# A change to a kernel

A Trainium2 kernel in raw Bass. Each change is traced through the code before it is run; then its result is given, and at the end why.

## The inputs

From the reference program:

~~~python
kernel_name = 'mk_prb_d2_jaxref_r8_2dc23b'
~~~

The reference program's inputs, by name, type and shape:

~~~text
L0_attn_x: float32 [4, 1024, 128]
L0_attn_Wq: float32 [128, 128]
L0_attn_bq: float32 [128]
L0_attn_Wkv: float32 [16, 128]
L0_attn_bkv: float32 [16]
L0_attn_Wo: float32 [128, 128]
L0_attn_bo: float32 [128]
L0_ffn_q_w: float32 [1024, 128]
L0_ffn_k_w: float32 [1024, 128]
L0_ffn_v_w: float32 [64, 128, 128]
L0_ffn_o_w: float32 [64, 128, 128]
L0_ffn_sel_v_w: float32 [64, 128]
L0_ffn_sel_o_w: float32 [64, 128]
L0_ffn_route_scale: float32 [1]
L1_attn_Wq: float32 [128, 128]
L1_attn_bq: float32 [128]
L1_attn_Wk: float32 [128, 128]
L1_attn_bk: float32 [128]
L1_attn_Wv: float32 [128, 128]
L1_attn_bv: float32 [128]
L1_attn_Wo: float32 [128, 128]
L1_attn_bo: float32 [128]
L1_attn_proj: float32 [16, 64, 8]
L1_ffn_gate_w: float32 [128, 8]
L1_ffn_gate_b: float32 [8]
L1_ffn_w1: float32 [8, 128, 512]
L1_ffn_b1: float32 [8, 512]
L1_ffn_w2: float32 [8, 512, 128]
L1_ffn_b2: float32 [8, 128]
L1_ffn_ws1: float32 [128, 512]
L1_ffn_bs1: float32 [512]
L1_ffn_ws2: float32 [512, 128]
L1_ffn_bs2: float32 [128]
~~~

## The kernel

This version passes the check below. Parts that the changes do not touch are left out, as marked.

~~~python
from contextlib import ExitStack
import numpy as np
import concourse.bass as bass
from concourse import mybir
ALU = mybir.AluOpType
ACT = mybir.ActivationFunctionType
AX = mybir.AxisListType
F32 = mybir.dt.float32
BF16 = mybir.dt.bfloat16
F32R = mybir.dt.float32r
P = 128
B, T, D = 4, 1024, 128
# ... lines 13 to 19 stand in the diff
HF, JF = 16, 64
FT = HF * JF // P
DN = float(HD) ** -0.25
RATIO = float(JF) ** -0.5
EPS_FEAT, EPS_DEN, LN_EPS = 1e-4, 1e-2, 1e-5
EM, HID = 8, 512
HT = HID // P
def spread(ap, n):
    return ap.unsqueeze(len(ap.shape)).to_broadcast([*ap.shape, n])
# ... lines 29 to 37 left out
        self.tiles, self.taken, self.home, self.n = tiles, [None] * len(tiles), {}, 0
# ... lines 39 to 41 left out
        before, self.taken[k] = self.taken[k], (sem, count)
        self.home[what] = self.tiles[k]
        return self.tiles[k], before
def upper(eng, hi, src):
    return eng.tensor_copy(hi.bitcast(F32R), src)
def lower(eng, lo, src, hi):
    return eng.tensor_tensor(lo.bitcast(F32R), src, hi, ALU.subtract)
def both(pair, cols=slice(None)):
# ... lines 50 to 55 left out
class Memory:
    def __init__(self, nc, ctx, tag, whole=None):
        self.nc, self.ctx, self.tag, self.whole = nc, ctx, tag, whole or ctx
    def sbuf(self, name, shape, dt=F32):
        return self.ctx.enter_context(self.nc.sbuf_tensor(f"{self.tag}_{name}", shape, dt))
    def psum(self, name, shape):
        return self.ctx.enter_context(self.nc.psum_tensor(f"{self.tag}_{name}", shape, F32))
    def sems(self, names):
        return [self.whole.enter_context(self.nc.semaphore(f"{self.tag}_{n}")) for n in names.split()]
# ... lines 65 to 67 left out
        last = v.bn_stats(bn[:, t, :], x[:, t, :])
# ... lines 69 to 87 left out
def top2(v, chain, p, tmp, order):
# ... lines 89 to 97 left out
    chain(v.scalar_tensor_tensor(out=q, in0=sel, scalar=-3.0e38, in1=p, op0=ALU.mult, op1=ALU.add))
    choose(q, tmp["second"])
    chain(v.tensor_tensor(q, c, spread(m, 8), ALU.is_equal))
    return sel, q
def prepare0(nc, whole, a, x, xnT, ident, order, w):
# ... lines 103 to 118 stand in the diff
            "xnT_made logits_made keys_made v32_made gates_exp k_kept k_step ks_ready gate_step")
        n_loads = 9
        with nc.Block() as block:
            @block.sync
            def _(sp):
                sp.dma_start(x[:, :, :], a["x"].rearrange("(t p) d -> p t d", p=P)).then_inc(x_loaded, 16)
# ... lines 125 to 131 stand in the diff
                ):
                    sp.dma_start(dst, src).then_inc(w_loaded, 16)
            @block.gpsimd
            def _(pool):
                pool.memset(ident[:, :], 0.0).then_inc(eye_zeroed, 1)
                pool.wait_ge(eye_zeroed, 1)
                pool.affine_select(out=ident[:, :], in_=ident[:, :], compare_op=ALU.not_equal, fill=1.0,
                                   base=0, pattern=[[-1, P]], channel_multiplier=1).then_inc(eye_ready, 1)
            @block.tensor
            def _(pe):
                pe.wait_ge(w_loaded, 16 * n_loads)
                pe.wait_ge(eye_ready, 1)
# ... lines 144 to 146 left out
                def turn(q):
                    pe.wait_ge(xn_ready, q + 1)
                    if q >= 2:
                        pe.wait_ge(xnT_made, q - 1)
                    for j in range(4):
                        last = pe.transpose(turned[q % 2][:, j * P:(j + 1) * P], xn[q % 2][:, j, :], ident[:, :])
                    last.then_inc(turned_made, 1)
                def project(q):
                    xq = xnT[:, q * 512:(q + 1) * 512]
# ... lines 156 to 158 left out
                    for j in range(4):
                        last = pe.matmul(logits[:, j, 0:160], xq[:, j * P:(j + 1) * P], selv[:, :], start=True, stop=True)
# ... lines 161 to 169 stand in the diff
                    project(2 * b)
                    project(2 * b + 1)
            @block.scalar
            def _(act):
# ... lines 174 to 178 left out
                def keep_turned(q):
                    act.wait_ge(turned_made, q + 1)
                    act.activation(xnT[:, q * 512:(q + 1) * 512], turned[q % 2][:, :], ACT.Copy).then_inc(xnT_made, 1)
                def sigmoid_exps_and_keys(q):
                    act.wait_ge(v32_made, q + 1)
                    act.activation(w["gate"][:, 4 * q:4 * q + 4, :], logits[:, :, 0:128], ACT.Exp,
                                   scale=-1.0).then_inc(gates_exp, 1)
# ... lines 186 to 195 stand in the diff
                    sigmoid_exps_and_keys(2 * b)
                    sigmoid_exps_and_keys(2 * b + 1)
            @block.vector
            def _(v):
                ln, ks, gs = Chain(v, ln_step), Chain(v, k_step), Chain(v, gate_step)
# ... lines 201 to 205 left out
                def normalise(q):
                    if q >= 2:
                        v.wait_ge(turned_made, q - 1)
                    for j in range(4):
                        t = 4 * q + j
                        last = v.tensor_scalar(xn[q % 2][:, j, :], x[:, t, :], st["mean"][:, t:t + 1],
                                               st["rstd"][:, t:t + 1], ALU.subtract, ALU.mult)
                    last.then_inc(xn_ready, 1)
                def keep_values(q):
                    v.wait_ge(logits_made, q + 1)
                    v.tensor_tensor(w["v32"][:, 4 * q:4 * q + 4, :], logits[:, :, 128:160],
# ... lines 217 to 227 stand in the diff
                    flat = w["gate"][:, b * TPB:(b + 1) * TPB, :].rearrange("p t (g e) -> p (t g) e", e=8)
                    gs(v.tensor_scalar(prob, flat, 1.0, None, ALU.add))
                    gs(v.reciprocal(prob, prob))
                    one, other = top2(v, gs, prob, tmp, order[:, :])
                    gs(v.tensor_tensor(one, one, other, ALU.add))
# ... lines 233 to 246 left out
                    split_keys(2 * b + 1)
                gates(B - 1)
# ... lines 249 to 263 stand in the diff
        prob = [m.sbuf(f"prob{k}", [P, T]) for k in range(2)]
        den = [m.sbuf(f"den{k}", [P, TPB]) for k in range(2)]
        probT = [m.sbuf(f"probT{k}", [P, TPB, 2 * P]) for k in range(2)]
        ctxT = [m.sbuf(f"ctxT{k}", [PS, 2, 2 * P]) for k in range(2)]
        rden, go = m.sbuf("rden", [P, 2]), m.sbuf("go", [P, TPB, ES])
        expA = [m.sbuf(f"expA{k}", [P, T]) for k in range(2)]
        sumsT, wq = qf[:, 0:512], qf[:, 512:512 + P]
# ... lines 271 to 278 stand in the diff
         peaks_turned, q_shifted, values_made, values_gated, v_step, v_ready) = m.sems(
            "y_made y_upper y_ready q_made q_kept q_step q_split peaks_made peaks_taken cut_step peaks_cut "
            "peaks_turned q_shifted values_made values_gated v_step v_ready")
        (scores_made, largest_found, probs_made, probs_turned, probT_kept, ctx_made, ctx_upper, ctx_ready, rden_made,
         go_ready, outputs_made, outputs_gated, o_step, x_added) = m.sems(
            "scores_made largest_found probs_made probs_turned probT_kept ctx_made ctx_upper ctx_ready rden_made "
            "go_ready outputs_made outputs_gated o_step x_added")
        scT_made, exps_made, sums_made, sums_kept, sums_turned, o_kept = m.sems(
            "scT_made exps_made sums_made sums_kept sums_turned o_kept")
        steps = range(N0)
# ... lines 289 to 295 stand in the diff
                        pe.wait_ge(*before)
                    return tile
                def make_y(n):
# ... lines 299 to 301 left out
                    pe.wait_ge(x_ready, n // HS + 1)
# ... lines 303 to 307 left out
                def queries(n):
                    if n not in steps:
                        return
                    pe.wait_ge(wq_ready, n + 1)
                    pe.wait_ge(x_ready, n // HS + 1)
# ... lines 313 to 317 left out
                def peak_scores(n, t, hh):
                    if n not in steps:
                        return
                    b = n // HS
                    if t == 0 and hh == 0:
# ... lines 323 to 330 stand in the diff
                        return
                    if t == 0:
                        pe.wait_ge(wv_ready, n + 1)
                        pe.wait_ge(x_ready, n // HS + 1)
                    ps = claim(("values", n, t), values_gated, TPB * n + t + 1)
                    for c in range(2):
                        last = matmul3(pe, ps[:, c * 512:(c + 1) * 512],
                                       both(xs[n // HS % 2], slice(t * P, (t + 1) * P)),
                                       both(wvs, slice(c * 512, (c + 1) * 512)))
                    last.then_inc(values_made, 1)
                def turn_peaks(n):
# ... lines 342 to 351 stand in the diff
                        return
                    if t == 0:
                        pe.wait_ge(y_ready, n + 1)
                    ps = claim(("scores", n, t), probs_made, TPB * n + t + 1)
# ... lines 356 to 359 left out
                def turn(n, t):
                    if n not in steps:
                        return
                    pe.wait_ge(probs_made, TPB * n + t + 1)
                    ps = claim(("probT", n, t), probT_kept, TPB * n + t + 1)
                    for c in range(TPB):
                        last = pe.transpose(ps[:, c * P:(c + 1) * P], prob[t % 2][:, c * P:(c + 1) * P], ident[:, :])
                    last.then_inc(probs_turned, 1)
# ... lines 368 to 379 left out
                def outputs(n, t):
                    if n not in steps:
                        return
                    if t == 0:
                        pe.wait_ge(wo_ready, n + 1)
# ... lines 385 to 391 left out
                def scores_by_key(n, k, hh):
                    if n not in steps:
                        return
                    b = n // HS
                    if k == 0 and hh == 0:
# ... lines 397 to 404 stand in the diff
                        return
                    if k == 0 and n:
                        pe.wait_ge(sums_kept, n)
                    pe.wait_ge(exps_made, 16 * n + 2 * k + 2)
                    for hh in range(2):
# ... lines 410 to 422 left out
                for i in range(-1, N0 + 1):
# ... lines 424 to 431 left out
                    turn(i, 0)
                    scores(i, 1)
                    peak_scores(n, 0, 0)
                    peak_scores(n, 0, 1)
                    sum_by_key(i, 0)
# ... lines 437 to 444 stand in the diff
                        if r in (2, 4, 6):
                            weigh(i, r // 2 - 1)
# ... lines 447 to 458 left out
                    weigh(i, 3)
                    turn_sums(i)
# ... lines 461 to 486 stand in the diff
                def lower_x(n):
                    if n not in steps or n % HS:
                        return
                    b = n // HS
                    pool.wait_ge(x_upper, b + 1)
                    lower(pool, xs[b % 2][:, 1, :], xnT[:, b * T:(b + 1) * T], xs[b % 2][:, 0, :]).then_inc(x_ready, 1)
                def lower_wq(n):
# ... lines 494 to 496 left out
                    lower(pool, wqs[:, 1, :], wq, wqs[:, 0, :]).then_inc(wq_ready, 1)
                def lower_wv(n):
# ... lines 499 to 510 stand in the diff
                    pool.wait_ge(qk_upper, n + 1)
                    lower(pool, qk[:, 1, :], w["qk"][:, n % HS, :], qk[:, 0, :]).then_inc(qk_ready, 1)
                def sum_values(n, t):
# ... lines 514 to 520 left out
                    pool.tensor_tensor(vs[n % 2][:, t, :], vprod[:, 0:P], vprod[:, P:2 * P], ALU.add).then_inc(v_ready, 1)
                def sum_outputs(n, t):
# ... lines 523 to 530 left out
                    pool.tensor_tensor(xt, xt, op[:, 0:P], ALU.add).then_inc(x_added, 1)
                for i in range(-1, N0 + 1):
                    n = i + 1
                    lower_wq(n)
                    lower_x(n)
                    lower_wv(n)
# ... lines 537 to 545 stand in the diff
                            sum_outputs(i, r + 1)
                            sum_values(n, r + 3)
# ... lines 548 to 551 left out
            def _(act):
                act.wait_ge(bq_ready, 1)
                def keep_y(n):
# ... lines 555 to 559 left out
                    act.activation(yT[:, 0, :].bitcast(F32R), ring.home["y", n][:, :], ACT.Copy,
                                   scale=SW_SCALE).then_inc(y_upper, 1)
                def keep_queries(n):
                    if n not in steps:
                        return
# ... lines 565 to 580 stand in the diff
                    k = TPB * n + t
# ... lines 582 to 584 left out
                    act.activation(prob[t % 2][:, :], ring.home["scores", n, t][:, :], ACT.Exp, bias=neg[t % 2][:, :],
                                   accum_out=den[n % 2][:, t:t + 1]).then_inc(probs_made, 1)
                def keep_turned(n, t):
# ... lines 588 to 593 left out
                    act.activation(probT[g % 2][:, :, (t % 2) * P:(t % 2 + 1) * P],
                                   ring.home["probT", n, t][:, :].rearrange("p (c q) -> p c q", c=TPB),
                                   ACT.Copy).then_inc(probT_kept, 1)
                def keep_ctx(n, g):
# ... lines 598 to 602 left out
                    act.activation(ctxT[g % 2][:, 0, :].bitcast(F32R), ctx_ps[:, 0:2 * P], ACT.Copy).then_inc(ctx_upper, 1)
                def exps(n, k, hh):
# ... lines 605 to 610 left out
                    act.activation(expA[hh][:, :], ring.home["scT", n, k, hh][:, :], ACT.Exp).then_inc(exps_made, 1)
                def keep_sums(n):
# ... lines 613 to 615 left out
                    act.wait_ge(q_split, min(n + 2, N0))
                    act.activation(sumsT[:, :], sums[:, :], ACT.Copy).then_inc(sums_kept, 1)
# ... lines 618 to 628 left out
                for i in range(-1, N0 + 1):
# ... lines 630 to 636 left out
                    for r in range(1, TPB):
# ... lines 638 to 641 left out
                            softmax(i, r + 1)
# ... lines 643 to 655 stand in the diff
                def upper_x(n):
                    if n not in steps or n % HS:
                        return
                    b = n // HS
                    if b >= 2:
                        v.wait_ge(scores_made, TPB * HS * (b - 1))
                    upper(v, xs[b % 2][:, 0, :], xnT[:, b * T:(b + 1) * T]).then_inc(x_upper, 1)
                def upper_wq(n):
                    if n not in steps:
                        return
                    v.wait_ge(wq_loaded, 16 * (n + 1))
                    if n:
                        v.wait_ge(q_made, n)
                    upper(v, wqs[:, 0, :], wq).then_inc(wq_upper, 1)
                def upper_wv(n):
                    if n not in steps:
                        return
# ... lines 673 to 686 stand in the diff
                    if n:
                        v.wait_ge(y_made, n)
                    upper(v, qk[:, 0, :], w["qk"][:, n % HS, :]).then_inc(qk_upper, 1)
                def split_queries(n):
                    if n not in steps:
                        return
# ... lines 693 to 702 stand in the diff
                        return
                    v.wait_ge(peaks_made, 16 * n + 2 * t + hh + 1)
                    v.tensor_reduce(peaks[:, t, hh:hh + 1], ring.home["peaks", n, t, hh][:, :], AX.X, ALU.max)\
                        .then_inc(peaks_taken, 1)
                def gate_values(n, t):
# ... lines 708 to 714 left out
                    v.tensor_tensor(vprod[:, :].rearrange("p (e d) -> p e d", e=ES),
                                    ring.home["values", n, t][:, :].rearrange("p (e d) -> p e d", e=ES),
                                    spread(gate, P), ALU.mult).then_inc(values_gated, 1)
                def cut_peaks(n):
                    if n not in steps:
                        return
                    v.wait_ge(peaks_taken, 16 * (n + 1))
# ... lines 722 to 732 stand in the diff
                    k = TPB * n + t
# ... lines 734 to 736 left out
                    v.tensor_reduce(neg[t % 2][:, :], ring.home["scores", n, t][:, :], AX.X, ALU.max, negate=True)\
                        .then_inc(largest_found, 1)
                def output_gates(n, g):
# ... lines 740 to 745 left out
                    v.tensor_tensor(go[:, 2 * g:2 * g + 2, :],
                                    w["gate"][:, b * TPB + 2 * g:b * TPB + 2 * g + 2, (h + HS) * ES:(h + HS + 1) * ES],
                                    spread(rden[:, :], ES), ALU.mult).then_inc(go_ready, 1)
                def lower_ctx(n, g):
# ... lines 750 to 752 left out
                    lower(v, ctxT[g % 2][:, 1, :], ctx_ps[:, 0:2 * P], ctxT[g % 2][:, 0, :]).then_inc(ctx_ready, 1)
                def gate_outputs(n, t):
# ... lines 755 to 761 left out
                    v.tensor_tensor(oprod[t % 2][:, :].rearrange("p (e d) -> p e d", e=ES),
                                    ring.home["outputs", n, t][:, :].rearrange("p (e d) -> p e d", e=ES),
                                    spread(go[:, t, :], P), ALU.mult).then_inc(outputs_gated, 1)
                def lower_y(n):
# ... lines 766 to 768 left out
                    v.scalar_tensor_tensor(out=yT[:, 1, :].bitcast(F32R), in0=ring.home["y", n][:, :], scalar=SW_SCALE,
                                           in1=yT[:, 0, :], op0=ALU.mult, op1=ALU.subtract).then_inc(y_ready, 1)
                for i in range(-1, N0 + 1):
# ... lines 772 to 776 left out
                    upper_qk(n)
# ... lines 778 to 784 stand in the diff
                    take_peaks(n, 0, 1)
# ... lines 786 to 791 stand in the diff
                            output_gates(i, r // 2 - 1)
# ... lines 793 to 798 left out
                            gate_outputs(i, 4)
# ... lines 800 to 805 stand in the diff
    with ExitStack() as ctx:
        m = Memory(nc, ctx, "c0", whole)
        half = T // H0
        wo, bo, ones = m.sbuf("wo", [P, D]), m.sbuf("bo", [1, D]), m.sbuf("ones", [1, P])
        rden = m.sbuf("rden", [P, TPB, H0])
# ... lines 811 to 813 left out
        loaded, ones_ready, rden_made, o_divided, o_turned, oT_kept, out_made, x_added = m.sems(
            "loaded ones_ready rden_made o_divided o_turned oT_kept out_made x_added")
        with nc.Block() as block:
            @block.sync
            def _(sp):
                sp.dma_start(wo[:, :], a["wo"]).then_inc(loaded, 16)
                sp.dma_start(bo[:, :], a["bo"].unsqueeze(0)).then_inc(loaded, 16)
            @block.vector
            def _(v):
                v.memset(ones[:, :], 1.0).then_inc(ones_ready, 1)
                for b in range(B):
                    tiles = w["o_all"][:, b * TPB:(b + 1) * TPB, :, :]
                    v.reciprocal(rden[:, :, :], tiles[:, :, :, HD]).then_inc(rden_made, 1)
# ... lines 827 to 829 left out
                    for side in range(2):
                        rows = slice(side * half, (side + 1) * half)
# ... lines 832 to 839 left out
                    v.tensor_tensor(xt, xt, out[:, :, :], ALU.add).then_inc(x_added, 1)
# ... lines 841 to 869 left out
def prepare1(nc, whole, a, x, xnT, ident, order, w):
    with ExitStack() as ctx:
# ... lines 872 to 879 left out
        logits = m.psum("logits", [P, 4, EM])
        (loaded, w_loaded, w1_upper, ln_step, var_ready, root_ready, xn_ready, turned_made, xnT_made, logits_made,
         lg_kept, mix_step, lg_ready, exps_made) = m.sems(
            "loaded w_loaded w1_upper ln_step var_ready root_ready xn_ready turned_made xnT_made logits_made "
            "lg_kept mix_step lg_ready exps_made")
        with nc.Block() as block:
            @block.sync
            def _(sp):
                sp.dma_start(gw[:, :], a["gate_w"]).then_inc(loaded, 16)
                sp.dma_start(gb[:, :], a["gate_b"].partition_broadcast(P)).then_inc(loaded, 16)
# ... lines 890 to 892 left out
                ):
                    sp.dma_start(dst, src).then_inc(w_loaded, 16)
# ... lines 895 to 897 left out
            def _(pe):
                pe.wait_ge(loaded, 32)
                def turn(q):
                    pe.wait_ge(xn_ready, q + 1)
                    if q >= 2:
                        pe.wait_ge(xnT_made, q - 1)
                    for j in range(4):
                        last = pe.transpose(turned[q % 2][:, j * P:(j + 1) * P], xn[q % 2][:, j, :], ident[:, :])
                    last.then_inc(turned_made, 1)
                def route(q):
# ... lines 908 to 920 left out
            def _(act):
                act.wait_ge(var_ready, 1)
                act.activation(st["rstd"][:, :], st["va"][:, :], ACT.Sqrt).then_inc(root_ready, 1)
                for q in range(2 * B):
                    act.wait_ge(turned_made, q + 1)
                    act.activation(xnT[:, q * 512:(q + 1) * 512], turned[q % 2][:, :], ACT.Copy).then_inc(xnT_made, 1)
# ... lines 927 to 933 left out
            def _(v):
# ... lines 935 to 947 left out
                def keep_logits(q):
                    v.wait_ge(logits_made, q + 1)
                    v.tensor_tensor(lg[:, 4 * q:4 * q + 4, :], logits[:, :, :],
                                    gb[:, :].unsqueeze(1).to_broadcast([P, 4, EM]), ALU.add).then_inc(lg_kept, 1)
# ... lines 952 to 957 left out
                upper(v, w["w1"][:, 0, :, :], w1[:, :, :]).then_inc(w1_upper, 1)
                v.wait_ge(lg_kept, 2 * B)
                one, other = top2(v, ch, lg[:, :, :], tmp, order[:, :])
                ch(v.tensor_tensor(one, one, other, ALU.add))
                v.tensor_tensor(lg[:, :, :], lg[:, :, :], spread(tmp["first"], 8), ALU.subtract).then_inc(lg_ready, 1)
# ... lines 963 to 968 left out
def main1(nc, whole, a, x, xnT, ident, w):
    with ExitStack() as ctx:
        m = Memory(nc, ctx, "m1", whole)
        wqT, wkT, wvT, woT = (m.sbuf(n, [D, D]) for n in ("wqT", "wkT", "wvT", "woT"))
        bqk, bv, bo = m.sbuf("bqk", [P, 2]), m.sbuf("bv", [P, D]), m.sbuf("bo", [1, D])
# ... lines 974 to 991 left out
        ring = Ring([m.psum(f"ring{k}", [P, T]) for k in range(3)])
# ... lines 993 to 1009 left out
        with nc.Block() as block:
# ... lines 1011 to 1019 left out
            def _(pe):
                pe.wait_ge(loaded, 16 * n_loads)
                pe.wait_ge(consts_ready, 1)
                def claim(what, sem, count):
                    tile, before = ring.take(what, sem, count)
                    if before:
                        pe.wait_ge(*before)
                    return tile
# ... lines 1028 to 1138 left out
                def bias(b, blk):
# ... lines 1140 to 1257 left out
            def _(v):
# ... lines 1259 to 1264 left out
                qchain, ochain = Chain(v, q_step), Chain(v, o_step)
# ... lines 1266 to 1394 left out
            def _(act):
# ... lines 1396 to 1403 left out
                def keep(b, side):
# ... lines 1405 to 1412 left out
                    col = 1 - side
                    act.activation(kT[:, :], ring.home["kq", j][:, :], ACT.Identity, bias=bqk[:, col:col + 1],
                                   scale=DN).then_inc(kT_kept, 1)
# ... lines 1416 to 1452 left out
                def gelu(b, blk, e, k):
# ... lines 1454 to 1457 left out
                    for c in range(2):
                        last = act.activation(hT[j % 2][:, 2 * k + c, :],
                                              ring.home["hid", 2 * j + k][:, c * 512:(c + 1) * 512], ACT.Gelu,
                                              bias=b1[:, e, 2 * k + c:2 * k + c + 1])
                    last.then_inc(gelu_done, 1)
                def keep_combine(b, blk):
# ... lines 1464 to 1467 left out
                    act.activation(cT[:, :], ring.home["c", u][0:EM + 1, 0:512], ACT.Copy).then_inc(cT_kept, 1)
                def keep_biases(b, blk):
# ... lines 1470 to 1473 left out
                    act.activation(biased[:, :, :], ring.home["bias", u][:, 0:512].rearrange("p (t d) -> p t d", t=4),
                                   ACT.Copy).then_inc(biased_made, 1)
# ... lines 1476 to 1559 left out
            def _(pool):
                pool.wait_ge(consts_ready, 1)
                def lower_x(b, blk):
                    u = 2 * b + blk
                    pool.wait_ge(x_upper, u + 1)
                    lower(pool, xhalf[:, 1, :], xnT[:, u * 512:(u + 1) * 512], xhalf[:, 0, :]).then_inc(x_split, 1)
                def square(b, side):
# ... lines 1567 to 1570 left out
                    pool.tensor_tensor(k2[:, :], kT[:, :], kT[:, :], ALU.mult).then_inc(k2_made, 1)
                def take_off(b, t):
# ... lines 1573 to 1578 left out
                    pool.tensor_tensor(kp[t % 2][:, :].rearrange("p (h j) -> p h j", h=HF),
                                       dd[:, t, :].rearrange("p (h j) -> p h j", h=HF),
                                       spread(shift[:, t, :], JF), ALU.subtract).then_inc(k_off, 1)
                def add_mixed(b, blk, e):
# ... lines 1583 to 1585 left out
                    pool.tensor_tensor(xt, xt, mixed[j % 2][:, :, :], ALU.add).then_inc(x_mixed, 1)
                    pool.wait_ge(x_mixed, j + 1)
                def add_biases(b, blk):
# ... lines 1589 to 1591 left out
                    pool.tensor_tensor(xt, xt, biased[:, :, :], ALU.add).then_inc(bias_added, 1)
                    pool.wait_ge(bias_added, u + 1)
                def add_attn(b, u):
                    xt = x[:, b * TPB + 4 * u:b * TPB + 4 * u + 4, :].rearrange("p t d -> p (t d)")
                    pool.wait_ge(out_kept, 2 * b + u + 1)
                    pool.tensor_tensor(xt, xt, attn[:, :], ALU.add).then_inc(attn_added, 1)
# ... lines 1598 to 1627 left out
def build(nc, a):
    with ExitStack() as whole:
        keep = Memory(nc, whole, "k").sbuf
        x, xnT = keep("x", [P, NT, D]), keep("xnT", [P, B * T])
        ident, order = keep("ident", [P, P]), keep("order", [P, 8])
        with ExitStack() as l0:
# ... lines 1634 to 1640 stand in the diff
                "o_all": keep0("o_all", [P, NT, H0, HD + 1]),
            }
            prepare0(nc, whole, a, x, xnT, ident, order, w)
            main0(nc, whole, a, x, xnT, ident, w)
# ... lines 1645 to 1652 left out
        with nc.semaphore("stored") as stored, nc.Block() as block:
            @block.sync
            def _(sp):
                sp.dma_start(a["out"].rearrange("(t p) d -> p t d", p=P), x[:, :, :]).then_inc(stored, 16)
                sp.wait_ge(stored, 16)
def layout(i):
    f = np.float32
# ... lines 1660 to 1685 stand in the diff
        half[h * HD:(h + 1) * HD, h] = 0.5
    for hh in range(2):
        vmask[hh * JF:(hh + 1) * JF, hh * HD:(hh + 1) * HD] = 1
        vmask[hh * JF:(hh + 1) * JF, 16 + hh] = 1
    selv = np.concatenate([get["L0_ffn_sel_v_w"].T, get["L0_ffn_sel_o_w"].T, wkv[HD:].T,
                           np.zeros((D, 32 - HD), f)], axis=1)
    bv = np.concatenate([bkv[HD:], np.ones(1, f), np.zeros(32 - HD - 1, f)])
# ... lines 1693 to 1719 left out
~~~

## The check

Each version is built for the chip and then run in the instruction-level simulator with its race detector on. The run must end, and the outputs must be finite and agree with the reference within bounds. A version can fail by a data race, a semaphore race, a deadlock, NaN or inf, wrong values, a read of memory that it has not written, or a refusal by the build. The simulator fills memory that was never written with NaN and refuses most reads of bytes that still belong to an earlier tile.

## Change 1, to the kernel above

~~~diff
--- before.py
+++ after.py
@@ -13,7 +13,6 @@
 NT = B * T // P
 TPB = T // P
 H0, HD = 16, 8
-SPLIT = 6
 HS, ES, PS = 8, 8, 128
 N0 = B * HS
 SW_SCALE = PS ** -0.5
@@ -103,16 +102,16 @@
     with ExitStack() as ctx:
         m = Memory(nc, ctx, "p0", whole)
         qw, kw = m.sbuf("qw", [P, HS, D]), m.sbuf("kw", [P, HS, D])
-        selv, wk = m.sbuf("selv", [D, 160]), m.sbuf("wk", [D, 2, P])
-        bv, bk, route = m.sbuf("bv", [P, 32]), m.sbuf("bk", [P, 2]), m.sbuf("route", [P, 1])
+        selv, wk = m.sbuf("selv", [D, 160]), m.sbuf("wk", [D, P])
+        bv, bk, route = m.sbuf("bv", [P, 32]), m.sbuf("bk", [P, 1]), m.sbuf("route", [P, 1])
         st = norm_memory(m)
         xn = [m.sbuf(f"xn{g}", [P, 4, D]) for g in range(2)]
-        kf, kh = m.sbuf("kf", [P, 2, 512]), m.sbuf("kh", [P, 2, 512], BF16)
+        kf = m.sbuf("kf", [P, 512])
         tmp = {n: m.sbuf(f"t2_{n}", [P, 128, 8])[:, :, :] for n in ("sel", "c", "q")} | {
             n: m.sbuf(f"t2_{n}", [P, 128])[:, :] for n in ("m", "first", "second")}
         prob = m.sbuf("t2_prob", [P, 128, 8])[:, :, :]
         turned = [m.psum(f"turned{g}", [P, 512]) for g in range(2)]
-        logits, keys, qk_ps = m.psum("logits", [P, 4, 256]), m.psum("keys", [P, 2, 512]), m.psum("qk", [P, HS, P])
+        logits, keys, qk_ps = m.psum("logits", [P, 4, 256]), m.psum("keys", [P, 512]), m.psum("qk", [P, HS, P])
         (x_loaded, w_loaded, eye_zeroed, eye_ready, ln_step, var_ready, root_ready, qk_made, xn_ready, turned_made,
          xnT_made, logits_made, keys_made, v32_made, gates_exp, k_kept, k_step, ks_ready, gate_step) = m.sems(
             "x_loaded w_loaded eye_zeroed eye_ready ln_step var_ready root_ready qk_made xn_ready turned_made "
@@ -125,7 +124,7 @@
                 for dst, src in (
                     (qw[:, :, :], a["q_w"].rearrange("(h p) d -> p h d", p=PS)),
                     (kw[:, :, :], a["k_w"].rearrange("(h p) d -> p h d", p=PS)),
-                    (selv[:, :], a["selv"]), (wk[:, :, :], a["wk"]),
+                    (selv[:, :], a["selv"]), (wk[:, :], a["wk"]),
                     (bv[:, :], a["bv"].partition_broadcast(P)), (bk[:, :], a["bk"]),
                     (route[:, :], a["route"].partition_broadcast(P)),
                     (order[:, :], a["order"].partition_broadcast(P)), (w["split"][:, :], a["split"]),
@@ -161,9 +160,7 @@
                     last.then_inc(logits_made, 1)
                     if q:
                         pe.wait_ge(k_kept, q)
-                    for hh in range(2):
-                        last = pe.matmul(keys[:, hh, :], wk[:, hh, :], xq, start=True, stop=True)
-                    last.then_inc(keys_made, 1)
+                    pe.matmul(keys[:, :], wk[:, :], xq, start=True, stop=True).then_inc(keys_made, 1)
                 for b in range(B):
                     turn(2 * b)
                     turn(2 * b + 1)
@@ -186,10 +183,7 @@
                     act.wait_ge(keys_made, q + 1)
                     if q:
                         act.wait_ge(ks_ready, q)
-                    for hh in range(2):
-                        act.activation(kf[:, hh, :], keys[:, hh, :], ACT.Identity, bias=bk[:, hh:hh + 1])
-                        last = act.activation(kh[:, hh, :], keys[:, hh, :], ACT.Identity, bias=bk[:, hh:hh + 1])
-                    last.then_inc(k_kept, 1)
+                    act.activation(kf[:, :], keys[:, :], ACT.Identity, bias=bk[:, :]).then_inc(k_kept, 1)
                 for b in range(B):
                     keep_turned(2 * b)
                     keep_turned(2 * b + 1)
@@ -217,11 +211,9 @@
                                     bv[:, :].unsqueeze(1).to_broadcast([P, 4, 32]), ALU.add).then_inc(v32_made, 1)
                 def split_keys(q):
                     v.wait_ge(k_kept, q + 1)
-                    ks(v.scalar_tensor_tensor(out=kf[:, :, :], in0=kh[:, :, :], scalar=w["split"][:, 2:3],
-                                              in1=kf[:, :, :], op0=ALU.mult, op1=ALU.add))
-                    ks(v.tensor_copy(kh[:, :, :], kf[:, :, :]))
-                    v.scalar_tensor_tensor(out=w["ks"][:, :, q * 512:(q + 1) * 512], in0=kh[:, :, :],
-                                           scalar=w["split"][:, 3:4], in1=kf[:, :, :],
+                    kq = w["ks"][:, q * 512:(q + 1) * 512]
+                    ks(upper(v, kq, kf[:, :]))
+                    v.scalar_tensor_tensor(out=kq.bitcast(F32R), in0=kq, scalar=w["split"][:, 1:2], in1=kf[:, :],
                                            op0=ALU.mult, op1=ALU.add).then_inc(ks_ready, 1)
                 def gates(b):
                     v.wait_ge(gates_exp, 2 * b + 2)
@@ -249,15 +241,15 @@
 def main0(nc, whole, a, x, xnT, ident, w):
     with ExitStack() as ctx:
         m = Memory(nc, ctx, "m0", whole)
-        bq, identb = m.sbuf("bq", [P, H0 // 2]), m.sbuf("identb", [P, P], BF16)
+        bq = m.sbuf("bq", [P, H0 // 2])
         wqs, qk = m.sbuf("wqs", [D, 2, P]), m.sbuf("qk", [D, 2, D])
-        wv, wo = m.sbuf("wv", [D, ES * PS]), m.sbuf("wo", [PS, ES * D])
+        wraw = m.sbuf("wraw", [D, ES * PS])
         wvs, wos = m.sbuf("wvs", [D, 2, ES * PS]), m.sbuf("wos", [PS, 2, ES * D])
         xs = [m.sbuf(f"xs{k}", [D, 2, T]) for k in range(2)]
-        qf, qh = m.sbuf("qf", [P, T]), m.sbuf("qh", [P, T], BF16)
-        qs = [m.sbuf(f"qs{k}", [P, T], BF16) for k in range(2)]
+        qf = m.sbuf("qf", [P, T])
+        qs = [m.sbuf(f"qs{k}", [P, T]) for k in range(2)]
         peaks, mrest = m.sbuf("peaks", [P, TPB, 2]), m.sbuf("mrest", [P, TPB, 2])
-        mparts = m.sbuf("mparts", [P, TPB, 2, 3], BF16)
+        mparts = m.sbuf("mparts", [P, TPB, 2, 2])
         vs = [m.sbuf(f"vs{k}", [P, TPB, PS]) for k in range(2)]
         yT = m.sbuf("yT", [D, 2, T])
         neg = [m.sbuf(f"neg{k}", [P, 1]) for k in range(2)]
@@ -271,8 +263,8 @@
         vprod, oprod = m.sbuf("vprod", [P, ES * P]), [m.sbuf(f"oprod{k}", [P, ES * P]) for k in range(2)]
         sums, ctx_ps = m.psum("sums", [P, 512]), m.psum("ctx", [P, 512])
         ring = Ring([m.psum(f"ring{k}", [P, T]) for k in range(3)])
-        (bq_loaded, eye_ready, bq_ready, wq_loaded, wv_loaded, wo_loaded) = m.sems(
-            "bq_loaded eye_ready bq_ready wq_loaded wv_loaded wo_loaded")
+        bq_loaded, bq_ready, wq_loaded, wv_loaded, wo_loaded = m.sems(
+            "bq_loaded bq_ready wq_loaded wv_loaded wo_loaded")
         x_upper, wq_upper, wv_upper, wo_upper, qk_upper, x_ready, wq_ready, wv_ready, wo_ready, qk_ready = m.sems(
             "x_upper wq_upper wv_upper wo_upper qk_upper x_ready wq_ready wv_ready wo_ready qk_ready")
         (y_made, y_upper, y_ready, q_made, q_kept, q_step, q_split, peaks_made, peaks_taken, cut_step, peaks_cut,
@@ -289,7 +281,6 @@
         with nc.Block() as block:
             @block.tensor
             def _(pe):
-                pe.wait_ge(eye_ready, 1)
                 def claim(what, sem, count):
                     tile, before = ring.take(what, sem, count)
                     if before:
@@ -323,8 +314,10 @@
                         pe.wait_ge(q_split, n + 1)
                     ps = claim(("peaks", n, t, hh), peaks_taken, 16 * n + 2 * t + hh + 1)
                     for c in range(2):
-                        last = pe.matmul(ps[:, c * 512:(c + 1) * 512], qs[n % 2][:, t * P:(t + 1) * P],
-                                         w["ks"][:, hh, b * T + c * 512:b * T + (c + 1) * 512], start=True, stop=True)
+                        rows = slice(64 * hh + 32 * c, 64 * hh + 32 * c + 32)
+                        last = pe.matmul(ps[:, c * 512:(c + 1) * 512], qs[n % 2][rows, t * P:(t + 1) * P].bitcast(F32R),
+                                         w["ks"][rows, b * T + c * 512:b * T + (c + 1) * 512].bitcast(F32R),
+                                         start=True, stop=True)
                     last.then_inc(peaks_made, 1)
                 def values(n, t):
                     if n not in steps:
@@ -342,10 +335,10 @@
                     if n not in steps:
                         return
                     pe.wait_ge(peaks_cut, n + 1)
-                    rows = claim(("peak rows", n), q_shifted, n + 1)[:, 0:512].bitcast(BF16)
+                    rows = claim(("peak rows", n), q_shifted, n + 1)
                     for t in range(TPB):
-                        last = pe.transpose(rows[0:6, t * P:(t + 1) * P],
-                                            mparts[:, t, :, :].rearrange("p h c -> p (h c)"), identb[:, :])
+                        last = pe.transpose(rows[:, t * P:(t + 1) * P],
+                                            mparts[:, t, :, :].unsqueeze(2).to_broadcast([P, 2, 32, 2]), ident[:, :])
                     last.then_inc(peaks_turned, 1)
                 def scores(n, t):
                     if n not in steps:
@@ -397,8 +390,10 @@
                         pe.wait_ge(q_shifted, n + 1)
                     ps = claim(("scT", n, k, hh), exps_made, 16 * n + 2 * k + hh + 1)
                     for c in range(2):
-                        last = pe.matmul(ps[:, c * 512:(c + 1) * 512], w["ks"][:, hh, b * T + k * P:b * T + (k + 1) * P],
-                                         qs[n % 2][:, c * 512:(c + 1) * 512], start=True, stop=True)
+                        rows = slice(64 * hh + 32 * c, 64 * hh + 32 * c + 32)
+                        last = pe.matmul(ps[:, c * 512:(c + 1) * 512],
+                                         w["ks"][rows, b * T + k * P:b * T + (k + 1) * P].bitcast(F32R),
+                                         qs[n % 2][rows, c * 512:(c + 1) * 512].bitcast(F32R), start=True, stop=True)
                     last.then_inc(scT_made, 1)
                 def sum_by_key(n, k):
                     if n not in steps:
@@ -437,8 +432,8 @@
                     for r in range(1, TPB):
                         scores_by_key(i, r, 0)
                         scores_by_key(i, r, 1)
+                        turn(i, r)
                         peak_scores(n, r, 0)
-                        turn(i, r)
                         peak_scores(n, r, 1)
                         if r < TPB - 1:
                             scores(i, r + 1)
@@ -461,26 +456,32 @@
             @block.sync
             def _(sp):
                 sp.dma_start(bq[:, :], a["bq"]).then_inc(bq_loaded, 16)
-                def load_ahead(n):
-                    h = n % HS
-                    if n:
-                        sp.wait_ge(wv_ready, n)
-                    sp.dma_start(wv[:, :].rearrange("d (e p) -> d e p", e=ES),
-                                 a["v_w"][h * ES:(h + 1) * ES, :, :].rearrange("e d p -> d e p")).then_inc(wv_loaded, 16)
+                def load_queries(n):
                     if n:
                         sp.wait_ge(q_split, n)
-                    sp.dma_start(wq, a["wq"][h, :, :]).then_inc(wq_loaded, 16)
-                def load(n):
+                    sp.dma_start(wq, a["wq"][n % HS, :, :]).then_inc(wq_loaded, 16)
+                def load_values(n):
                     h = n % HS
-                    if n:
-                        sp.wait_ge(wo_ready, n)
-                    sp.dma_start(wo[:, :].rearrange("p (e d) -> p e d", e=ES),
+                    if n == 1:
+                        sp.wait_ge(wv_ready, 1)
+                    elif n:
+                        sp.wait_ge(wo_ready, n - 1)
+                    sp.dma_start(wraw[:, :].rearrange("d (e p) -> d e p", e=ES),
+                                 a["v_w"][h * ES:(h + 1) * ES, :, :].rearrange("e d p -> d e p")).then_inc(wv_loaded, 16)
+                def load_outputs(n):
+                    h = n % HS
+                    sp.wait_ge(wv_ready, min(n + 2, N0))
+                    sp.dma_start(wraw[:, :].rearrange("p (e d) -> p e d", e=ES),
                                  a["o_w"][h * ES:(h + 1) * ES, :, :].rearrange("e p d -> p e d")).then_inc(wo_loaded, 16)
-                load_ahead(0)
+                load_queries(0)
+                load_values(0)
+                load_queries(1)
+                load_values(1)
                 for i in steps:
-                    if i + 1 in steps:
-                        load_ahead(i + 1)
-                    load(i)
+                    load_outputs(i)
+                    if i + 2 in steps:
+                        load_queries(i + 2)
+                        load_values(i + 2)
             @block.gpsimd
             def _(pool):
                 vchain, ochain = Chain(pool, v_step), Chain(pool, o_step)
@@ -499,12 +500,12 @@
                     if n not in steps:
                         return
                     pool.wait_ge(wv_upper, n + 1)
-                    lower(pool, wvs[:, 1, :], wv[:, :], wvs[:, 0, :]).then_inc(wv_ready, 1)
+                    lower(pool, wvs[:, 1, :], wraw[:, :], wvs[:, 0, :]).then_inc(wv_ready, 1)
                 def lower_wo(n):
                     if n not in steps:
                         return
                     pool.wait_ge(wo_upper, n + 1)
-                    lower(pool, wos[:, 1, :], wo[:, :], wos[:, 0, :]).then_inc(wo_ready, 1)
+                    lower(pool, wos[:, 1, :], wraw[:, :], wos[:, 0, :]).then_inc(wo_ready, 1)
                 def lower_qk(n):
                     if n not in steps:
                         return
@@ -537,9 +538,10 @@
                     sum_outputs(i - 1, 6)
                     lower_qk(n)
                     sum_outputs(i - 1, 7)
-                    lower_wo(i)
                     for r in range(3):
                         sum_values(n, r)
+                        if r == 1:
+                            lower_wo(i)
                     for r in range(0, 6, 2):
                         sum_outputs(i, r)
                         if r < 4:
@@ -565,16 +567,8 @@
                     act.wait_ge(q_made, n + 1)
                     if n:
                         act.wait_ge(q_split, n)
-                    for out in (qf, qh):
-                        last = act.activation(out[:, :], ring.home["queries", n][:, :], ACT.Identity,
-                                              bias=bq[:, n % HS:n % HS + 1], scale=HD ** -0.5)
-                    last.then_inc(q_kept, 1)
-                def keep_peaks(n):
-                    if n not in steps:
-                        return
-                    act.wait_ge(peaks_turned, n + 1)
-                    act.activation(qs[n % 2][96:102, :], ring.home["peak rows", n][0:6, 0:512].bitcast(BF16),
-                                   ACT.Copy).then_inc(q_shifted, 1)
+                    act.activation(qf[:, :], ring.home["queries", n][:, :], ACT.Identity,
+                                   bias=bq[:, n % HS:n % HS + 1], scale=HD ** -0.5).then_inc(q_kept, 1)
                 def softmax(n, t):
                     if n not in steps:
                         return
@@ -643,13 +637,11 @@
                         if r in (2, 4, 6):
                             keep_ctx(i, r // 2 - 1)
                     keep_y(n)
-                    keep_peaks(n)
                     keep_sums(i)
                     keep_ctx(i, 3)
                     keep_o(i)
             @block.vector
             def _(v):
-                v.tensor_copy(identb[:, :], ident[:, :]).then_inc(eye_ready, 1)
                 v.wait_ge(bq_loaded, 16)
                 v.tensor_scalar(bq[:, :], bq[:, :], HD ** -0.5, None, ALU.mult).then_inc(bq_ready, 1)
                 qchain, cchain = Chain(v, q_step), Chain(v, cut_step)
@@ -673,14 +665,14 @@
                     v.wait_ge(wv_loaded, 16 * (n + 1))
                     if n:
                         v.wait_ge(values_made, TPB * n)
-                    upper(v, wvs[:, 0, :], wv[:, :]).then_inc(wv_upper, 1)
+                    upper(v, wvs[:, 0, :], wraw[:, :]).then_inc(wv_upper, 1)
                 def upper_wo(n):
                     if n not in steps:
                         return
                     v.wait_ge(wo_loaded, 16 * (n + 1))
                     if n:
                         v.wait_ge(outputs_made, TPB * n)
-                    upper(v, wos[:, 0, :], wo[:, :]).then_inc(wo_upper, 1)
+                    upper(v, wos[:, 0, :], wraw[:, :]).then_inc(wo_upper, 1)
                 def upper_qk(n):
                     if n not in steps:
                         return
@@ -693,10 +685,9 @@
                     v.wait_ge(q_kept, n + 1)
                     if n >= 2:
                         v.wait_ge(scT_made, 16 * (n - 1))
-                    qchain(v.scalar_tensor_tensor(out=qf[:, :], in0=qh[:, :], scalar=w["split"][:, 0:1], in1=qf[:, :],
-                                                  op0=ALU.mult, op1=ALU.add))
-                    qchain(v.tensor_copy(qh[:, :], qf[:, :]))
-                    v.scalar_tensor_tensor(out=qs[n % 2][:, :], in0=qh[:, :], scalar=w["split"][:, 1:2], in1=qf[:, :],
+                    qchain(upper(v, qs[n % 2][:, :], qf[:, :]))
+                    v.scalar_tensor_tensor(out=qs[n % 2][:, :].bitcast(F32R), in0=qs[n % 2][:, :],
+                                           scalar=w["split"][:, 0:1], in1=qf[:, :],
                                            op0=ALU.mult, op1=ALU.add).then_inc(q_split, 1)
                 def take_peaks(n, t, hh):
                     if n not in steps:
@@ -722,11 +713,16 @@
                     if n:
                         v.wait_ge(peaks_turned, n)
                     cchain(v.tensor_scalar(mrest[:, :, :], peaks[:, :, :], -1.0, None, ALU.mult))
-                    cchain(v.tensor_copy(mparts[:, :, :, 0], mrest[:, :, :]))
-                    cchain(v.tensor_tensor(mrest[:, :, :], mrest[:, :, :], mparts[:, :, :, 0], ALU.subtract))
-                    cchain(v.tensor_copy(mparts[:, :, :, 1], mrest[:, :, :]))
-                    v.tensor_tensor(mparts[:, :, :, 2], mrest[:, :, :], mparts[:, :, :, 1], ALU.subtract)\
+                    cchain(v.tensor_copy(mparts[:, :, :, 0].bitcast(F32R), mrest[:, :, :]))
+                    v.tensor_tensor(mparts[:, :, :, 1], mrest[:, :, :], mparts[:, :, :, 0], ALU.subtract)\
                         .then_inc(peaks_cut, 1)
+                def shift_queries(n):
+                    if n not in steps:
+                        return
+                    v.wait_ge(peaks_turned, n + 1)
+                    v.scalar_tensor_tensor(out=qs[n % 2][:, :].bitcast(F32R), in0=ring.home["peak rows", n][:, :],
+                                           scalar=w["split"][:, 2:3], in1=qs[n % 2][:, :],
+                                           op0=ALU.mult, op1=ALU.add).then_inc(q_shifted, 1)
                 def find_largest(n, t):
                     if n not in steps:
                         return
@@ -778,7 +774,6 @@
                     gate_outputs(i - 1, 7)
                     find_largest(i, 0)
                     split_queries(n)
-                    upper_wo(i)
                     gate_values(n, 0)
                     find_largest(i, 1)
                     take_peaks(n, 0, 0)
@@ -786,6 +781,8 @@
                     for r in range(1, TPB):
                         take_peaks(n, r, 0)
                         take_peaks(n, r, 1)
+                        if r == 1:
+                            upper_wo(i)
                         if r < TPB - 1:
                             find_largest(i, r + 1)
                         if r in (2, 4, 6):
@@ -800,6 +797,7 @@
                         gate_values(n, r)
                     gate_outputs(i, 5)
                     lower_y(n)
+                    shift_queries(n)
                     output_gates(i, 3)
                     lower_ctx(i, 3)
 def close0(nc, whole, a, x, ident, w):
@@ -1634,7 +1632,7 @@
             keep0 = Memory(nc, l0, "l0").sbuf
             w = {
                 "gate": keep0("gate", [P, NT, 2 * HS * ES]),
-                "ks": keep0("ks", [P, 2, B * T], BF16),
+                "ks": keep0("ks", [P, B * T]),
                 "split": keep0("split", [P, 4]),
                 "v32": keep0("v32", [P, NT, 32]),
                 "qk": keep0("qk", [P, HS, P]),
@@ -1660,26 +1658,18 @@
     get = {k: np.asarray(v) for k, v in i.items()}
     wq, bq = get["L0_attn_Wq"], get["L0_attn_bq"]
     wkv, bkv = get["L0_attn_Wkv"], get["L0_attn_bkv"]
-    rows = SPLIT * HD
     wqs, bqs = np.zeros((H0 // 2, D, P), f), np.zeros((P, H0 // 2), f)
-    wks, bks = np.zeros((D, 2, P), f), np.zeros((P, 2), f)
-    for g in range(SPLIT):
-        for hh in range(2):
-            at = slice(hh * rows + g * HD, hh * rows + (g + 1) * HD)
-            wks[:, hh, at] = wkv[:HD].T
-            bks[at, hh] = bkv[:HD]
+    wks, bks, split = np.zeros((D, P), f), np.zeros((P, 1), f), np.zeros((P, 4), f)
+    for g in range(4):
+        shifts = slice(32 * g, 32 * g + 2)
+        bks[shifts], split[shifts, 2] = 1, 1
+        for part in range(3):
+            at = slice(32 * g + 2 + part * HD, 32 * g + 2 + (part + 1) * HD)
+            wks[:, at], bks[at, 0] = wkv[:HD].T, bkv[:HD]
+            split[at, 0], split[at, 1] = -(part == 2), -(part == 1)
             for pair in range(H0 // 2):
-                h = slice((2 * pair + hh) * HD, (2 * pair + hh + 1) * HD)
-                wqs[pair][:, at] = wq[h].T
-                bqs[at, pair] = bq[h]
-    for hh in range(2):
-        bks[96 + 3 * hh:99 + 3 * hh, hh] = 1
-    split = np.zeros((P, 4), f)
-    for col, classes in ((0, (0, 0, 0, 1, 1, 2)), (2, (0, 1, 2, 0, 1, 0))):
-        for hh in range(2):
-            for g, c in enumerate(classes):
-                at = slice(hh * rows + g * HD, hh * rows + (g + 1) * HD)
-                split[at, col], split[at, col + 1] = -(c >= 1), -(c == 2)
+                h = slice((2 * pair + g // 2) * HD, (2 * pair + g // 2 + 1) * HD)
+                wqs[pair][:, at], bqs[at, pair] = wq[h].T, bq[h]
     proj, half, vmask = np.zeros((P, HF * JF), f), np.zeros((P, HF), f), np.zeros((P, 18), f)
     for h in range(HF):
         proj[h * HD:(h + 1) * HD, h * JF:(h + 1) * JF] = get["L1_attn_proj"][h].T
~~~

### Trace

1. The hunks in order.
   - `SPLIT` is dropped.
   - prepare0: `wk`, `bk`, `kf` and `keys` shrink to one half, and `kh` goes.
   - The `wk` load, the keys matmul (one instead of two) and the ACT copy into `kf` follow that.
   - `split_keys` becomes two DVE instructions into fp32 `ks`.
   - main0 memory: `identb`, `qh`, `wv` and `wo` go. `wraw` is the one staging buffer, `qs` is fp32 and `mparts` is fp32 with 2 parts.
   - `eye_ready` and its PE wait go.
   - `peak_scores` and `scores_by_key` use 32-row F32R slices.
   - `turn_peaks` transposes a broadcast into all 128 rows.
   - On PE, `turn(i, r)` moves ahead of `peak_scores(n, r, 0)`.
   - The SP load program is rewritten around `wraw`.
   - Pool: `lower_wv` and `lower_wo` read `wraw`, and `lower_wo(i)` moves after `sum_values(n, 1)`.
   - ACT: `keep_queries` does one copy, and `keep_peaks` goes.
   - DVE: `split_queries`, `cut_peaks` and the position of `upper_wo` change, and `shift_queries` is new.
   - build and layout: `ks` is `[P, B * T]`; weights and `split` are laid out for four groups of 32 rows.

2. Key split. `upper(v, kq, kf)` writes the rounded part to `ks`, and the chain orders it before the next read. The next instruction writes `split * kq + kf` in place over the same elements. Rows with `split[:, 1]` 0 hold the high part; rows with -1 hold the low part. For parts 0, 1, 2 the keys are hi, lo, hi and the queries hi, hi, lo, giving three product terms. Every row of `kf` is written, since `wks` has all 128 columns and `bks` all 128 rows. `bks[shifts] = 1` gives key rows of 1 at 32g and 32g+1. These values are consistent.

3. Row slices. `rows = 64*hh + 32*c` gives starts 0, 32, 64 and 96, which are legal row groups. Group g belongs to head `g // 2`, so hh=0 takes groups 0 and 1 and hh=1 takes 2 and 3. The two matmuls of one tile sit in different row tiles, and the PSUM page of the Trainium skill forbids those from sharing a bank at the same time. Columns c*512 in fp32 place c=0 and c=1 in separate 2 KiB banks. No conflict there.

4. `turn_peaks`. The input is `[P, 2, 32, 2]`, 128 columns with index 64*hh + 2*k + part. Rows 32g and 32g+1 therefore hold parts 0 and 1 of head g//2. The 8 transposes fill `rows[:, 0:1024]`, all of the ring tile. `shift_queries` multiplies by `split[:, 2]`, which is 1 at those rows and 0 elsewhere, and every element it reads was written. Is the `qs` overwrite ordered against `peak_scores(n)`? `cut_peaks` waits for `peaks_taken` 16(n+1), `turn_peaks` waits for `peaks_cut`, and `shift_queries` waits for `peaks_turned`. Ordered. The readers wait with `pe.wait_ge(q_shifted, n + 1)`, which the new DVE instruction increments. Whether the builder takes a 4-D transpose input is not settled by the printed lines.

5. Removed `eye_ready` wait. It guarded `identb`. `ident` was finished in prepare0, in an earlier block, so nothing reads unwritten bytes.

6. Space. Per partition `ks` was 2*4096*2 = 16 KiB and is now 4096*4 = 16 KiB. `qs` grows by 4 KiB, while one 4 KiB weight buffer, `qh` (2 KiB) and `identb` go. No growth.

7. Loads, first trips. SP issues queries(0), values(0), then queries(1) after `q_split` 1 and values(1) after `wv_ready` 1, so `wraw` has been read by both `upper_wv(0)` and `lower_wv(0)`. At i=0, `load_outputs(0)` waits for `wv_ready` min(2, 32) = 2, so values(1) is consumed. Then `load_values(2)` waits for `wo_ready` n-1 = 1, which `lower_wo(0)` gives. Values and outputs alternate on `wraw`, each waiting for the other's last reader.

8. Could this circle? `upper_wo(i)` needs `load_outputs(i)`, which needs `lower_wv(i + 1)`; that stands early on Pool in step i, before `lower_wo(i)`. `load_values(i + 1)` needs `lower_wo(i - 1)`, a step earlier. `load_queries(i + 2)` needs `split_queries(i + 1)`, printed before `upper_wo(i)` on DVE. No cycle shows; some neighbouring calls are left out.

9. A middle trip, i=15: `load_outputs(15)` waits for `wv_ready` 17, and `load_values(17)` waits for `wo_ready` 16. Then `load_outputs(16)` waits for `wv_ready` 18, which follows values(17) and hence outputs(15)'s readers. The protection of outputs(i) against outputs(i+1) comes only through the values load between them.

10. The last trips. N0 = B*HS = 32. At i=29: `load_outputs(29)`, `load_queries(31)`, `load_values(31)` after `wo_ready` 30. At i=30: `load_outputs(30)` waits for `wv_ready` min(32, 32) = 32. `i + 2 = 32` is not in `steps`, so no values load follows. At i=31: `load_outputs(31)` waits for `wv_ready` min(33, 32) = 32, which has already been met.

11. Does something else hold `load_outputs(31)`? Its body has only `sp.wait_ge(wv_ready, min(n + 2, N0))`. The old `load` had `sp.wait_ge(wo_ready, n)`, which would have been 31 here; that line is gone. `wv_ready` 32 comes from `lower_wv(31)` in step 30, ahead of `lower_wo(30)` on Pool, so it says nothing of outputs(30). SP issues both DMAs into all of `wraw` back to back. The DMA page of the Trainium skill states that two DMAs on one queue are not ordered in their writes; only the completion semaphore orders them.

12. Consequences. The two DMA writes of `wraw` are unordered, and `upper_wo(30)` and `lower_wo(30)` read `wraw` unordered with the write of outputs(31). Also `v.wait_ge(wo_loaded, 16 * 31)` can be met by increments of either DMA in flight, a semaphore hazard born of the same missing wait. The overlapping write arises when SP issues the second DMA, before that wait can be satisfied.

13. Weighing: the arithmetic and row layout hold, the new DVE read is guarded, and no early deadlock shows. The fault at i=31 is independent of timing, since no wait orders the two loads. Forecast: a data race on `wraw` near the end of main0, with a semaphore race on `wo_loaded` the closest alternative.

Verdict before the run: it fails with a data race (chance of passing: 4 in 100).

### Result

The version was refused by the build.

~~~text
AssertionError: matmul: the stationary operand (lhsT) lowers to [[32, 128], [2, 2], [0, 32], [1, 2]], which must be a [K, M] pattern with exactly one free dimension (got 4 dims including the partition dim); slice or rearrange lhsT so its free dims merge (the compiler back end: "RHS AP can only have one free dimension")
  line 1642, in build: main0(nc, whole, a, x, xnT, ident, w)
  line 282, in main0: @block.tensor
  line 452, in _: turn_peaks(n)
  line 340, in turn_peaks: last = pe.transpose(rows[:, t * P:(t + 1) * P],
~~~

## Trying a fix

The message rejects `pe.transpose` in `turn_peaks(n)`: its stationary operand lowers to [[32, 128], [2, 2], [0, 32], [1, 2]]. The 32 is the row of `mparts` (TPB*2*2), 128 the partitions; the rest are head, zero-step repeat and part. The change's `unsqueeze(2).to_broadcast([P, 2, 32, 2])` makes these three free dims, which cannot merge. The repair must supply one contiguous run of 128 finite columns with the parts at 32g and 32g+1. Other columns meet a zero in `split[:, 2]`, so windows for different t may overlap: part k of tile t sits at 32g+2t+k, window t starts at 2t, and the last ends at 142. A `mparts` row of 144 suffices, zeroed once. Steps 10 to 12 also hold: `load_outputs(31)` lacks the wait for `wo_ready` 31, restored here.

~~~diff
--- before.py
+++ after.py
@@ -249,6 +249,6 @@
         qf = m.sbuf("qf", [P, T])
         qs = [m.sbuf(f"qs{k}", [P, T]) for k in range(2)]
-        peaks, mrest = m.sbuf("peaks", [P, TPB, 2]), m.sbuf("mrest", [P, TPB, 2])
-        mparts = m.sbuf("mparts", [P, TPB, 2, 2])
+        peaks, mrest = m.sbuf("peaks", [P, TPB, 2]), m.sbuf("mrest", [P, 2, 2, TPB])
+        mparts = m.sbuf("mparts", [P, P + 2 * TPB])
         vs = [m.sbuf(f"vs{k}", [P, TPB, PS]) for k in range(2)]
         yT = m.sbuf("yT", [D, 2, T])
@@ -339,5 +339,5 @@
                     for t in range(TPB):
                         last = pe.transpose(rows[:, t * P:(t + 1) * P],
-                                            mparts[:, t, :, :].unsqueeze(2).to_broadcast([P, 2, 32, 2]), ident[:, :])
+                                            mparts[:, 2 * t:2 * t + P], ident[:, :])
                     last.then_inc(peaks_turned, 1)
                 def scores(n, t):
@@ -472,4 +472,6 @@
                     h = n % HS
                     sp.wait_ge(wv_ready, min(n + 2, N0))
+                    if n:
+                        sp.wait_ge(wo_ready, n)
                     sp.dma_start(wraw[:, :].rearrange("p (e d) -> p e d", e=ES),
                                  a["o_w"][h * ES:(h + 1) * ES, :, :].rearrange("e p d -> p e d")).then_inc(wo_loaded, 16)
@@ -646,4 +648,5 @@
                 v.tensor_scalar(bq[:, :], bq[:, :], HD ** -0.5, None, ALU.mult).then_inc(bq_ready, 1)
                 qchain, cchain = Chain(v, q_step), Chain(v, cut_step)
+                cchain(v.memset(mparts[:, :], 0.0))
                 def upper_x(n):
                     if n not in steps or n % HS:
@@ -713,7 +716,11 @@
                     if n:
                         v.wait_ge(peaks_turned, n)
-                    cchain(v.tensor_scalar(mrest[:, :, :], peaks[:, :, :], -1.0, None, ALU.mult))
-                    cchain(v.tensor_copy(mparts[:, :, :, 0].bitcast(F32R), mrest[:, :, :]))
-                    v.tensor_tensor(mparts[:, :, :, 1], mrest[:, :, :], mparts[:, :, :, 0], ALU.subtract)\
+                    for c in range(2):
+                        cchain(v.tensor_scalar(mrest[:, :, c, :], peaks[:, :, :].rearrange("p t h -> p h t"),
+                                               -1.0, None, ALU.mult))
+                    rest = mrest[:, :, :, :].rearrange("p h c t -> p (h c) t")
+                    parts = mparts[:, 0:P].rearrange("p (g s k) -> p g s k", g=4, k=2)
+                    cchain(v.tensor_copy(parts[:, :, 0:TPB, 0].bitcast(F32R), rest))
+                    v.tensor_tensor(parts[:, :, 0:TPB, 1], rest, parts[:, :, 0:TPB, 0], ALU.subtract)\
                         .then_inc(peaks_cut, 1)
                 def shift_queries(n):
~~~

Each window lowers to one free dim of 128 unit steps, and rows 32g and 32g+1 get the same parts as intended. The chained memset makes every filler column finite and precedes `peaks_cut`. `mparts` grows by 448 bytes and `mrest` by 64 per partition, well under the 2 KiB that `qh` gave up. The restored SP wait repeats an ordering the earlier loads already had. Risks are a pattern the builder dislikes, or a fault of order among left-out lines. Chance of passing: 66 in 100.

The patched version passed the check.

The run confirms that the builder takes `mparts[:, 2 * t:2 * t + P]` and that the outputs agree; the patched version was not run on a chip. The patch cures the refusal, giving up a little space, one memset at the start and a second negation per step. The try asks for more than the message does when it says that the repair must supply one contiguous run: the message asks for one free dimension and does not name its step. The contiguous window is the form that this patch chose. The `wo_ready` wait went in with it and was not tested alone; by the printed waits it adds order only at `load_outputs(31)`.

## Why change 1 failed

The rule comes from the message: the stationary operand of a plain matmul (not DoubleRow), and so the input of `pe.transpose`, may have one free dimension once its free dims are merged. A step of 0 between steps of 2 and 1 merges with neither. Before the change, `rearrange("p h c -> p (h c)")` gave one run of 6 columns.

For the second fault the rule is that a buffer may be loaded again only after its last readers. The old `load` kept it with `sp.wait_ge(wo_ready, n)`.

On a chip. The build refuses this version, so no program exists and nothing reaches a chip.

The trace in hindsight. Step 4 met the deciding line and left it open: "Whether the builder takes a 4-D transpose input is not settled by the printed lines." The input's steps were never written down. The Trainium skill's TensorE page gives a transpose as `out = in.T @ identity`, with `lhsT` the stationary operand, so the broadcast is the operand loaded as weights. The final step then dropped the question and put the race first, though a build refusal precedes any run. The last sentence of step 7 is also too wide for the whole load program: values(1) follows values(0), and outputs(31) follows outputs(30) with no wait for the readers of outputs(30), as steps 10 and 11 found.

The race of steps 11 and 12 was never run, since the build stopped first. Its count holds: `min(31 + 2, 32)` is 32, already met at i=30, so nothing holds `load_outputs(31)` behind the readers of outputs(30). The patched version does not have it, because `load_outputs(n)` there also waits for `wo_ready` n, here 31.

To carry over. When a change feeds a broadcast or multi-dim view to `pe.transpose` or as `lhsT` of a matmul, write out its step and count pairs and check that the free dims merge into one. Settle that before ranking any fault that needs a run.
